# Two graph-attention layers with residual layer norms over 32 graphs, written as one hand-synchronised five-engine software pipeline

A Trainium2 kernel in raw Bass, reviewed for correctness before it was run.

## The reference

~~~python
import numpy as np
import jax
import jax.numpy as jnp
def _softmax(x, axis=-1):
    return jax.nn.softmax(x, axis=axis)
def _gelu(x):
    return jax.nn.gelu(x, approximate=True)
def _silu(x):
    return jax.nn.silu(x)
def _sigmoid(x):
    return jax.nn.sigmoid(x)
def _layernorm(x, axis=-1, eps=1e-05):
    m = jnp.mean(x, axis=axis, keepdims=True)
    v = jnp.var(x, axis=axis, keepdims=True)
    return (x - m) / jnp.sqrt(v + eps)
def _scatter_add(tgt, idx, src, axis=0):
    return tgt.at[idx].add(src)
def _segment_sum(src, seg, n):
    return jax.ops.segment_sum(src, seg, n)
kernel_name = 'mk_adj_resnorm_d2_adj_r2_bcf7e0'
def setup_inputs(seed: int=0):
    np.random.seed(seed)
    _w = jnp.asarray
    def _rec_inputs():
        import jax
        import jax.numpy as jnp
        _gk = jax.random.key(seed)
        x = 7.22e-05 + 1 * jax.random.normal(jax.random.fold_in(_gk, 1), (32, 256, 256), jnp.float32)
        _a = jax.random.bernoulli(jax.random.fold_in(_gk, 2), 0.015625, (32, 256, 256))
        _a = jnp.logical_or(_a, jnp.swapaxes(_a, -1, -2))
        _a = jnp.logical_or(_a, jnp.eye(256, dtype=bool))
        _af = _a.astype(jnp.float32)
        _af = _af * jax.random.uniform(jax.random.fold_in(_gk, 3), (32, 256, 256), jnp.float32, 0.05, 1)
        adj = _af
        return (x, adj)
    x, adj = _rec_inputs()
    def _L0_gnn_setup():
        import jax, jax.numpy as jnp
        import numpy as np
        B, N, D = (8, 1024, 256)
        key = jax.random.key(seed)
        ks = jax.random.split(key, 8)
        scale = 0.5 / np.sqrt(D)
        x = jax.random.normal(ks[0], (B, N, D), dtype=jnp.float32)
        adj = jax.random.uniform(ks[1], (B, N, N), dtype=jnp.float32)
        Wq_w = jax.random.normal(ks[2], (D, D), dtype=jnp.float32) * scale
        Wk_w = jax.random.normal(ks[3], (D, D), dtype=jnp.float32) * scale
        Wv_w = jax.random.normal(ks[4], (D, D), dtype=jnp.float32) * scale
        Wq_b = jnp.zeros((D,), dtype=jnp.float32)
        Wk_b = jnp.zeros((D,), dtype=jnp.float32)
        Wv_b = jnp.zeros((D,), dtype=jnp.float32)
        return {'x': x, 'adj': adj, 'Wq_w': Wq_w, 'Wq_b': Wq_b, 'Wk_w': Wk_w, 'Wk_b': Wk_b, 'Wv_w': Wv_w, 'Wv_b': Wv_b}
    _L0_gnn_all = _L0_gnn_setup()
    _L0_gnn_in = {k: v for k, v in _L0_gnn_all.items() if k in ('Wq_w', 'Wq_b', 'Wk_w', 'Wk_b', 'Wv_w', 'Wv_b')}
    del _L0_gnn_all
    def _L1_gnn_setup():
        import jax, jax.numpy as jnp
        import numpy as np
        EMBED_DIM = 256
        NUM_HEADS = 8
        HEAD_DIM = EMBED_DIM // NUM_HEADS
        SCALE = HEAD_DIM ** (-0.5)
        B, S = (16, 512)
        key = jax.random.key(seed)
        ks = jax.random.split(key, 12)
        init = lambda k, shape: jax.random.normal(k, shape, dtype=jnp.float32) * EMBED_DIM ** (-0.5)
        return {'x': jax.random.normal(ks[0], (B, S, EMBED_DIM), dtype=jnp.float32), 'adj_matrix': jax.random.uniform(ks[1], (B, S, S), dtype=jnp.float32), 'bond_matrix': jax.random.uniform(ks[2], (B, S, S), dtype=jnp.float32), 'Wq': init(ks[3], (EMBED_DIM, EMBED_DIM)), 'bq': jnp.zeros((EMBED_DIM,), jnp.float32), 'Wk': init(ks[4], (EMBED_DIM, EMBED_DIM)), 'bk': jnp.zeros((EMBED_DIM,), jnp.float32), 'Wv': init(ks[5], (EMBED_DIM, EMBED_DIM)), 'bv': jnp.zeros((EMBED_DIM,), jnp.float32), 'Wo': init(ks[6], (EMBED_DIM, EMBED_DIM)), 'bo': jnp.zeros((EMBED_DIM,), jnp.float32), 'seq_len': S}
    _L1_gnn_all = _L1_gnn_setup()
    _L1_gnn_in = {k: v for k, v in _L1_gnn_all.items() if k in ('Wq', 'bq', 'Wk', 'bk', 'Wv', 'bv', 'Wo', 'bo')}
    del _L1_gnn_all
    return {'x': x, 'adj': adj, 'L0_gnn_Wq_w': _L0_gnn_in['Wq_w'], 'L0_gnn_Wq_b': _L0_gnn_in['Wq_b'], 'L0_gnn_Wk_w': _L0_gnn_in['Wk_w'], 'L0_gnn_Wk_b': _L0_gnn_in['Wk_b'], 'L0_gnn_Wv_w': _L0_gnn_in['Wv_w'], 'L0_gnn_Wv_b': _L0_gnn_in['Wv_b'], 'L1_gnn_Wq': _L1_gnn_in['Wq'], 'L1_gnn_bq': _L1_gnn_in['bq'], 'L1_gnn_Wk': _L1_gnn_in['Wk'], 'L1_gnn_bk': _L1_gnn_in['bk'], 'L1_gnn_Wv': _L1_gnn_in['Wv'], 'L1_gnn_bv': _L1_gnn_in['bv'], 'L1_gnn_Wo': _L1_gnn_in['Wo'], 'L1_gnn_bo': _L1_gnn_in['bo']}
def reference(x, adj, L0_gnn_Wq_w, L0_gnn_Wq_b, L0_gnn_Wk_w, L0_gnn_Wk_b, L0_gnn_Wv_w, L0_gnn_Wv_b, L1_gnn_Wq, L1_gnn_bq, L1_gnn_Wk, L1_gnn_bk, L1_gnn_Wv, L1_gnn_bv, L1_gnn_Wo, L1_gnn_bo):
    import jax
    import jax.numpy as jnp
    def _L0_gnn_ref(x, adj, Wq_w, Wq_b, Wk_w, Wk_b, Wv_w, Wv_b):
        import jax, jax.numpy as jnp
        import numpy as np
        B, N, D = (8, 1024, 256)
        query = jnp.einsum('bnd,od->bno', x, Wq_w) + Wq_b
        keyt = jnp.einsum('bnd,od->bno', x, Wk_w) + Wk_b
        value = jnp.einsum('bnd,od->bno', x, Wv_w) + Wv_b
        weight = jnp.einsum('bqd,bkd->bqk', query, keyt)
        weight = adj * jnp.exp(weight)
        weight = weight / jnp.sum(weight, axis=2, keepdims=True)
        return jnp.einsum('bqk,bkd->bqd', weight, value)
    def _L1_gnn_ref(x, adj_matrix, bond_matrix, Wq, bq, Wk, bk, Wv, bv, Wo, bo, seq_len):
        import jax, jax.numpy as jnp
        import numpy as np
        EMBED_DIM = 256
        NUM_HEADS = 8
        HEAD_DIM = EMBED_DIM // NUM_HEADS
        SCALE = HEAD_DIM ** (-0.5)
        B, S = (16, 512)
        b = x.shape[0]
        def proj(W, bias):
            y = jnp.einsum('bse,fe->bsf', x, W) + bias
            return y.reshape(b, seq_len, NUM_HEADS, HEAD_DIM).transpose(0, 2, 1, 3)
        q, k, v = (proj(Wq, bq), proj(Wk, bk), proj(Wv, bv))
        scores = jnp.einsum('bhqd,bhkd->bhqk', q, k) * SCALE
        mask = (adj_matrix + bond_matrix)[:, None, :, :]
        scores = scores * mask
        attn = jax.nn.softmax(scores, axis=-1)
        ctx = jnp.einsum('bhqk,bhkd->bhqd', attn, v)
        ctx = ctx.transpose(0, 2, 1, 3).reshape(b, seq_len, EMBED_DIM)
        return jnp.einsum('bse,fe->bsf', ctx, Wo) + bo
    x = _layernorm(x + _L0_gnn_ref(x, adj, L0_gnn_Wq_w, L0_gnn_Wq_b, L0_gnn_Wk_w, L0_gnn_Wk_b, L0_gnn_Wv_w, L0_gnn_Wv_b), axis=-1)
    x = _layernorm(x + _L1_gnn_ref(x, adj, adj, L1_gnn_Wq, L1_gnn_bq, L1_gnn_Wk, L1_gnn_bk, L1_gnn_Wv, L1_gnn_bv, L1_gnn_Wo, L1_gnn_bo, 256), axis=-1)
    return x
_drawn_inputs = setup_inputs
def setup_inputs(seed=0):
    import zlib
    import numpy as np
    out = dict(_drawn_inputs(seed))
    spreads = {'L0_gnn_Wq_b': (0.0, 0.1),
     'L0_gnn_Wk_b': (0.0, 0.8),
     'L0_gnn_Wv_b': (0.0, 0.1),
     'L1_gnn_bq': (0.0, 0.8),
     'L1_gnn_bk': (0.0, 0.8),
     'L1_gnn_bv': (0.0, 0.1),
     'L1_gnn_bo': (0.0, 0.1)}
    factors = {}
    for name, (base, spread) in spreads.items():
        noise = np.random.default_rng([zlib.crc32(name.encode()), seed]).standard_normal(out[name].shape)
        drawn = base * np.exp(spread * noise) if base else spread * noise
        out[name] = jnp.asarray(drawn.astype(out[name].dtype))
    for name, factor in factors.items():
        out[name] = (out[name] * factor).astype(out[name].dtype)
    return out
~~~

## The kernel

A first version; none has passed the check yet.

The kernel runs both attention layers for 32 graphs in one pass. Step t works on three stages at once: layer 0 of graph t+2, the layer-1 projections of graph t+1, and the layer-1 heads of graph t with the output of graph t-1. Layer 0 folds Wq and Wk into one matrix. Accuracy-critical products split fp32 into high and low float32r parts, and layer 1 stacks those parts along the contraction so that one matmul gives a head's full score. All ordering is by counted semaphores, with peeled first and last steps around a two-step `Fori`.

~~~python
from contextlib import ExitStack
import concourse.bass as bass
from concourse import mybir
F32 = mybir.dt.float32
F32R = mybir.dt.float32r
ALU = mybir.AluOpType
ACT = mybir.ActivationFunctionType
P = 128
B = 32
N = 256
D = 256
C = N // P
HEADS = 8
HD = D // HEADS
GROUPS = 2
PER_GROUP = HEADS // GROUPS
SCALE = 2.0 * float(HD) ** -0.5
EPS = 1e-5
LOWEST = -3.0e38
ACT_PT = (0, 1, 2, 4, 5, 6)
class Graph:
    def __init__(self, loop, offset):
        self.loop, self.offset = loop, offset
        self.parity = offset % 2
        self.peeled = isinstance(loop, int)
    def __add__(self, k):
        return Graph(self.loop, self.offset + k)
    @property
    def valid(self):
        return not self.peeled or 0 <= self.offset < B
    @property
    def index(self):
        return self.offset if self.peeled else self.loop * 2 + self.offset
    def count(self, n=1, k=None):
        k = n if k is None else k
        if self.peeled:
            return self.offset * n + k if self.offset < B else B * n
        return self.loop * (2 * n) + (self.offset * n + k)
    def count_of_parity(self, n=16):
        if self.peeled:
            return (self.offset // 2 + 1) * n
        return self.loop * n + (self.offset // 2 + 1) * n
    @property
    def started(self):
        return not self.peeled or self.offset >= 0
def build(nc, x, adj, wq0, bq0, wk0, bk0, wv0, bv0, wq1, bq1, wk1, bk1, wv1, bv1, wo1, bo1, out):
    ctx = ExitStack()
    with ctx:
        def sb(name, shape, dt=F32):
            return ctx.enter_context(nc.sbuf_tensor(name, [P, *shape], dt))
        def sem(name):
            return ctx.enter_context(nc.semaphore(name))
        weights = {"wq0": wq0, "wk0": wk0, "wv0": wv0, "wq1": wq1, "wk1": wk1, "wv1": wv1, "wo1": wo1}
        natural = {n: sb(n + "_sb", [C, D]) for n in weights}
        split_names = ("m0", "wv0", "wq1", "wk1", "wv1")
        w_hi = {n: sb(n + "_hi", [C, D], F32R) for n in split_names}
        w_lo = {n: sb(n + "_lo", [C, D], F32R) for n in split_names}
        woT = sb("woT", [C, D])
        ident = sb("ident", [P])
        bq0_col, bk0_col, bq1_col, bk1_col, bv1_col = (sb(n, [C]) for n in ("bq0_col", "bk0_col", "bq1_col", "bk1_col", "bv1_col"))
        bv0_row, bo1_row = sb("bv0_row", [D]), sb("bo1_row", [D])
        out_bias = sb("out_bias", [D])
        g_bias = sb("g_bias", [C])
        key_row = sb("key_row", [D])
        key_const = sb("key_const", [1])
        minus_half = sb("minus_half", [C])
        x_sb = [sb(f"x{i}", [C, D]) for i in range(2)]
        adj_front = [sb(f"adj_front{i}", [C, N]) for i in range(2)]
        x_plus = sb("x_plus", [C, D])
        xT_hi, xT_lo = sb("xT_hi", [C, N], F32R), sb("xT_lo", [C, N], F32R)
        g_hi, g_lo = sb("g_hi", [C, N], F32R), sb("g_lo", [C, N], F32R)
        v0_sb = sb("v0_sb", [C, D])
        row_dot = sb("row_dot", [C])
        row_bias = sb("row_bias", [C])
        scratch = sb("scratch", [C, D])
        p0 = sb("p0", [C, N])
        p0m = sb("p0m", [C, N])
        sum0, rsum0 = sb("sum0", [C]), sb("rsum0", [C])
        p0T_sb = sb("p0T_sb", [C, N])
        h0 = sb("h0", [C, D])
        x1 = [sb(f"x1_{i}", [C, D]) for i in range(2)]
        x1T_hi, x1T_lo = sb("x1T_hi", [C, N], F32R), sb("x1T_lo", [C, N], F32R)
        q_parts, k_parts = (sb(n, [2, C, N], F32R) for n in ("q_parts", "k_parts"))
        q_stack = [sb(f"q_stack{i}", [HEADS, N], F32R) for i in range(2)]
        k_stack = [sb(f"k_stack{i}", [HEADS, N], F32R) for i in range(2)]
        v1_sb = [sb(f"v1_{i}", [C, D]) for i in range(2)]
        adj_heads = [sb(f"adj_heads{i}", [C, N]) for i in range(2)]
        masked = [sb(f"masked{i}", [C, N]) for i in range(2)]
        probs = [sb(f"probs{i}", [C, N]) for i in range(2)]
        pT_sb = [sb(f"pT{h}", [C, N]) for h in range(HEADS)]
        row_max = sb("row_max", [HEADS, C])
        neg_max = sb("neg_max", [HEADS, C])
        row_sum = [sb(f"row_sum{i}", [C, HEADS]) for i in range(2)]
        rsum = sb("rsum", [C, HEADS])
        rsum_wide = sb("rsum_wide", [C, D])
        r_sb = sb("r_sb", [GROUPS, N])
        oT_sb = sb("oT_sb", [GROUPS, N])
        x1_plus = [sb(f"x1_plus{i}", [C, D]) for i in range(2)]
        h1 = sb("h1", [C, D])
        out_sb = [sb(f"out{i}", [C, D]) for i in range(2)]
        stats = [sb(f"stats{i}", [C, 6]) for i in range(2)]
        mean_var = [sb(f"mean_var{i}", [C, 2]) for i in range(2)]
        var_eps, rstd, shift, neg_shift = ([sb(f"{n}{i}", [C]) for i in range(2)] for n in ("var_eps", "rstd", "shift", "neg_shift"))
        def bank(name):
            return ctx.enter_context(nc.psum_tensor(name, [P, 2, 256], F32))
        score_ps = [bank(f"score_ps{i}") for i in range(2)]
        pT_ps = [bank(f"pT_ps{i}") for i in range(2)]
        oT_ps = bank("oT_ps")
        work = [bank(f"work{i}") for i in range(3)]
        xT_ps, v0_ps, k_ps, p0T_ps = [work[0]] * 4
        g_ps, q_ps, r_ps, y_ps = [work[1]] * 4
        x1T_ps, s0_ps, v1_ps, a0_ps = [work[2]] * 4
        x_landed, adjf_landed, adjh_landed = ([sem(f"{n}{i}") for i in range(2)] for n in ("x_landed", "adjf_landed", "adjh_landed"))
        q_stacked, k_stacked, out_stored = ([sem(f"{n}{i}") for i in range(2)] for n in ("q_stacked", "k_stacked", "out_stored"))
        weights_landed, ident_zero, consts_made = sem("weights_landed"), sem("ident_zero"), sem("consts_made")
        setup_ps_full, setup_hi, setup_copied = sem("setup_ps_full"), sem("setup_hi"), sem("setup_copied")
        xT_full, g_full, v0_full, s0_full, p0T_full, a0_full = (sem(n + "_full") for n in ("xT", "g", "v0", "s0", "p0T", "a0"))
        x1T_full, q_full, k_full, v1_full = (sem(n + "_full") for n in ("x1T", "q", "k", "v1"))
        score_full, pT_full, oT_full, r_full, y_full = (sem(n + "_full") for n in ("score", "pT", "oT", "r", "y"))
        xT_hi_done, xT_lo_done, g_hi_done, g_lo_done, v0_done = (sem(n + "_done") for n in ("xT_hi", "xT_lo", "g_hi", "g_lo", "v0"))
        row_dot_done, row_bias_done, p0_done, p0m_done, rsum0_done, p0T_done, h0_done = (
            sem(n + "_done") for n in ("row_dot", "row_bias", "p0", "p0m", "rsum0", "p0T", "h0"))
        x_plus_done, x1_done, x1_plus_done = sem("x_plus_done"), sem("x1_done"), sem("x1_plus_done")
        x1T_hi_done, x1T_lo_done, q_hi_done, q_lo_done, k_hi_done, k_lo_done, v1_done = (
            sem(n + "_done") for n in ("x1T_hi", "x1T_lo", "q_hi", "q_lo", "k_hi", "k_lo", "v1"))
        masked_done, neg_max_done, probs_done = sem("masked_done"), sem("neg_max_done"), sem("probs_done")
        pT_by_act, pT_by_dve = sem("pT_by_act"), sem("pT_by_dve")
        rsum_wide_done = sem("rsum_wide_done")
        rsum_done, r_done, oT_done, h1_done = sem("rsum_done"), sem("r_done"), sem("oT_done"), sem("h1_done")
        stats_done, mean_var_done, norm_chain = ([sem(f"{n}{i}") for i in range(2)] for n in ("stats_done", "mean_var_done", "norm_chain"))
        out_done = sem("out_done")
        f32 = lambda ap: ap.bitcast(F32)
        n_act = len(ACT_PT)
        n_dve = HEADS - n_act
        block = ctx.enter_context(nc.Block())
        SETUP = [*split_names, "wo1", "cols", "rows", "out_bias"]
        FIRST_LOOPED, PAIRS = 1, (B - 4) // 2
        def pipeline(eng, step):
            for t in range(-2, FIRST_LOOPED):
                step(Graph(0, t))
            with eng.Fori(0, PAIRS) as loop:
                for u in range(2):
                    step(Graph(loop, FIRST_LOOPED + u))
            for t in range(FIRST_LOOPED + 2 * PAIRS, B + 1):
                step(Graph(0, t))
        SETUP_LOADS = 7 + 5 + 2
        act_pt_before = [sum(1 for a in ACT_PT if a < h) for h in range(HEADS + 1)]
        @block.sync
        def _(sp):
            for n, w in weights.items():
                sp.dma_start(natural[n][:], w.rearrange("(c p) d -> p c d", p=P)).then_inc(weights_landed, 16)
            def load_x(g):
                sp.dma_start(x_sb[g.parity][:], x[g.index].rearrange("(c p) d -> p c d", p=P)).then_inc(x_landed[g.parity], 16)
            def load_adj(g, tiles, landed):
                sp.dma_start(tiles[g.parity][:], adj[g.index].rearrange("(c p) d -> p c d", p=P)).then_inc(landed[g.parity], 16)
            load_x(Graph(0, 0))
            load_adj(Graph(0, 0), adj_front, adjf_landed)
            with nc.allow_non_contiguous_dma(reason="a few hundred bias values, once"):
                for tile, b in ((bq0_col, bq0), (bk0_col, bk0), (bq1_col, bq1), (bk1_col, bk1), (bv1_col, bv1)):
                    sp.dma_start(tile[:], b.rearrange("(c p) -> p c", p=P)).then_inc(weights_landed, 16)
                for tile, b in ((bv0_row, bv0), (bo1_row, bo1)):
                    sp.dma_start(tile[:], b.rearrange("(a d) -> a d", a=1).to_broadcast([P, D])).then_inc(weights_landed, 16)
            def stack(parts, stacks, order, stacked, g):
                for c, part in enumerate(order):
                    for r in range(PER_GROUP):
                        sp.dma_start(f32(stacks[g.parity][HD * c:HD * c + HD, r:HEADS:PER_GROUP, :]),
                                     f32(parts[HD * r:HD * r + HD, part, :, :])).then_inc(stacked[g.parity], 16)
            def step(t):
                front, mid, tail = t + 2, t + 1, t + (-1)
                nxt = front + 1
                if nxt.valid:
                    if (nxt + (-2)).started:
                        sp.wait_ge(xT_full, (nxt + (-2)).count())
                        sp.nop(nofuse=True)
                        sp.wait_ge(row_dot_done, (nxt + (-2)).count(C))
                        sp.wait_ge(x_plus_done, (nxt + (-2)).count())
                    sp.nop(nofuse=True)
                    load_x(nxt)
                    if (nxt + (-2)).started:
                        sp.wait_ge(p0m_done, (nxt + (-2)).count(C))
                    sp.nop(nofuse=True)
                    load_adj(nxt, adj_front, adjf_landed)
                if mid.valid:
                    if (mid + (-2)).started:
                        sp.wait_ge(masked_done, (mid + (-2)).count(HEADS * C))
                    sp.nop(nofuse=True)
                    load_adj(mid, adj_heads, adjh_landed)
                    if (mid + (-2)).started:
                        sp.wait_ge(score_full, (mid + (-2)).count(HEADS))
                    sp.wait_ge(q_lo_done, mid.count(C))
                    sp.nop(nofuse=True)
                    stack(q_parts, q_stack, (0, 1, 0, 1), q_stacked, mid)
                    sp.wait_ge(k_lo_done, mid.count(C))
                    sp.nop(nofuse=True)
                    stack(k_parts, k_stack, (0, 1, 1, 0), k_stacked, mid)
                if tail.valid:
                    sp.wait_ge(out_done, tail.count())
                    sp.nop(nofuse=True)
                    sp.dma_start(out[tail.index].rearrange("(c p) d -> p c d", p=P), out_sb[tail.parity][:]).then_inc(out_stored[tail.parity], 16)
            pipeline(sp, step)
            for i in range(2):
                sp.wait_ge(out_stored[i], 16 * (B // 2))
        @block.gpsimd
        def _(pool):
            nc.gpsimd.memset(ident[:], 0.0).then_inc(ident_zero, 1)
            nc.gpsimd.memset(minus_half[:], -0.5).then_inc(consts_made, 1)
            pool.wait_ge(ident_zero, 1)
            nc.gpsimd.affine_select(out=ident[:], in_=ident[:], compare_op=ALU.not_equal, fill=1.0, base=0,
                                    pattern=[[-1, P]], channel_multiplier=1).then_inc(consts_made, 1)
            pool.wait_ge(consts_made, 2)
            pool.wait_ge(weights_landed, 16 * SETUP_LOADS)
            def layer_norm(i, g, h, result, signal):
                pool.wait_ge(mean_var_done[i], g.count(C))
                pool.nop(nofuse=True)
                nc.gpsimd.tensor_scalar(var_eps[i][:], mean_var[i][:, :, 1], 1.0, EPS, ALU.mult, ALU.add).then_inc(norm_chain[i], 1)
                pool.wait_ge(norm_chain[i], g.count(4, 1))
                nc.gpsimd.tensor_tensor(rstd[i][:], var_eps[i][:], minus_half[:], ALU.pow).then_inc(norm_chain[i], 1)
                pool.wait_ge(norm_chain[i], g.count(4, 2))
                nc.gpsimd.tensor_tensor(shift[i][:], mean_var[i][:, :, 0], rstd[i][:], ALU.mult).then_inc(norm_chain[i], 1)
                pool.wait_ge(norm_chain[i], g.count(4, 3))
                pool.nop(nofuse=True)
                nc.gpsimd.tensor_scalar(neg_shift[i][:], shift[i][:], -1.0, 0.0, ALU.mult, ALU.add).then_inc(norm_chain[i], 1)
                pool.wait_ge(norm_chain[i], g.count(4, 4))
                pool.nop(nofuse=True)
                for c in range(C):
                    last = nc.gpsimd.tensor_scalar(result[:, c, :], h[:, c, :], rstd[i][:, c:c + 1], neg_shift[i][:, c:c + 1],
                                                   ALU.mult, ALU.add)
                last.then_inc(signal, 1)
            def step(t):
                front, mid, tail = t + 2, t + 1, t + (-1)
                if mid.valid:
                    if (mid + (-2)).started:
                        pool.wait_ge(x1_plus_done, (mid + (-2)).count())
                        pool.wait_ge(x1T_full, (mid + (-2)).count())
                    layer_norm(0, mid, h0, x1[mid.parity], x1_done)
                if front.valid:
                    pool.wait_ge(x_landed[front.parity], front.count_of_parity())
                    if (front + (-1)).started:
                        pool.wait_ge(h0_done, (front + (-1)).count(C))
                    for c in range(C):
                        last = nc.gpsimd.tensor_tensor(x_plus[:, c, :], x_sb[front.parity][:, c, :], bv0_row[:], ALU.add)
                    last.then_inc(x_plus_done, 1)
                if t.valid:
                    if t.peeled and t.offset == 0:
                        pool.wait_ge(setup_copied, len(SETUP))
                    pool.wait_ge(x1_done, t.count())
                    if (t + (-2)).started:
                        pool.wait_ge(h1_done, (t + (-2)).count(C))
                    for c in range(C):
                        last = nc.gpsimd.tensor_tensor(x1_plus[t.parity][:, c, :], x1[t.parity][:, c, :], out_bias[:], ALU.add)
                    last.then_inc(x1_plus_done, 1)
                if tail.valid:
                    pool.wait_ge(rsum_done, tail.count())
                    if (tail + (-1)).started:
                        pool.wait_ge(r_full, (tail + (-1)).count())
                    pool.nop(nofuse=True)
                    nc.gpsimd.tensor_scalar(rsum_wide[:].rearrange("p c (h d) -> p (c h) d", d=HD),
                                            rsum[:].rearrange("p c h -> p (c h)").unsqueeze(2).to_broadcast([P, C * HEADS, HD]),
                                            1.0, 0.0, ALU.mult, ALU.add).then_inc(rsum_wide_done, 1)
                    if (tail + (-2)).started:
                        pool.wait_ge(out_stored[tail.parity], (tail + (-2)).count_of_parity())
                    layer_norm(1, tail, h1, out_sb[tail.parity], out_done)
            pipeline(pool, step)
        @block.tensor
        def _(pe):
            def three_passes(dst, lhs, rhs, lhs_cols, rhs_cols=slice(0, D)):
                terms = [(lhs[a][:, k, lhs_cols], rhs[b][:, k, rhs_cols]) for k in range(C) for a, b in ((0, 0), (0, 1), (1, 0))]
                for n, (left, right) in enumerate(terms):
                    mm = nc.tensor.matmul(dst, left, right, start=(n == 0), stop=(n == len(terms) - 1))
                return mm
            def transposes(dst, src):
                for a in range(C):
                    for c in range(C):
                        mm = nc.tensor.transpose(dst[:, a, c * P:(c + 1) * P], src[:, c, a * P:(a + 1) * P], ident[:])
                return mm
            pe.wait_ge(consts_made, 2)
            pe.wait_ge(weights_landed, 16 * SETUP_LOADS)
            for i, name in enumerate(SETUP):
                ps = work[i % len(work)]
                if i >= 3:
                    pe.wait_ge(setup_copied, i - 2)
                if name == "m0":
                    for a in range(C):
                        for k in range(C):
                            mm = nc.tensor.matmul(ps[:, a, :], natural["wq0"][:, k, a * P:(a + 1) * P], natural["wk0"][:, k, :],
                                                  start=(k == 0), stop=(k == C - 1))
                elif name == "cols":
                    for a in range(C):
                        for k in range(C):
                            nc.tensor.matmul(ps[:, 0, a:a + 1], natural["wk0"][:, k, a * P:(a + 1) * P], bq0_col[:, k:k + 1],
                                             start=(k == 0), stop=(k == C - 1))
                    for k in range(C):
                        mm = nc.tensor.matmul(ps[:, 0, C:C + 1], bq0_col[:, k:k + 1].to_broadcast([P, P]), bk0_col[:, k:k + 1],
                                              start=(k == 0), stop=(k == C - 1))
                elif name == "rows":
                    for k in range(C):
                        mm = nc.tensor.matmul(ps[:, 0, :], bk0_col[:, k:k + 1].to_broadcast([P, P]), natural["wq0"][:, k, :],
                                              start=(k == 0), stop=(k == C - 1))
                elif name == "out_bias":
                    pe.wait_ge(setup_copied, SETUP.index("wo1") + 1)
                    for k in range(C):
                        mm = nc.tensor.matmul(ps[:, 0, :], bv1_col[:, k:k + 1].to_broadcast([P, P]), woT[:, k, :],
                                              start=(k == 0), stop=(k == C - 1))
                else:
                    mm = transposes(ps, natural[name])
                mm.then_inc(setup_ps_full, 1)
            pe.wait_ge(setup_copied, len(SETUP))
            def transpose_head(g, h):
                pe.wait_ge(probs_done, g.count(HEADS * C, (h + 1) * C))
                before, hb = (g, h - 2) if h >= 2 else (g + (-1), h + HEADS - 2)
                if before.started:
                    if hb in ACT_PT:
                        pe.wait_ge(pT_by_act, before.count(n_act, act_pt_before[hb + 1]))
                    else:
                        pe.wait_ge(pT_by_dve, before.count(n_dve, hb + 1 - act_pt_before[hb + 1]))
                transposes(pT_ps[h % 2], probs[h % 2]).then_inc(pT_full, 1)
            def attend(g, group):
                last = (group + 1) * PER_GROUP
                pe.wait_ge(pT_by_act, g.count(n_act, act_pt_before[last]))
                if last > act_pt_before[last]:
                    pe.wait_ge(pT_by_dve, g.count(n_dve, last - act_pt_before[last]))
                if group == 0:
                    pe.wait_ge(v1_done, g.count())
                    if (g + (-1)).started:
                        pe.wait_ge(oT_done, (g + (-1)).count())
                for k in range(C):
                    for r in range(PER_GROUP):
                        h = group * PER_GROUP + r
                        mm = nc.tensor.matmul(oT_ps[HD * r:HD * r + HD, group, :], v1_sb[g.parity][:, k, h * HD:(h + 1) * HD],
                                              pT_sb[h][:, k, :], start=(k == 0), stop=(k == C - 1), tile_position=(0, HD * r))
                mm.then_inc(oT_full, 1)
            def step(t):
                front, mid, tail = t + 2, t + 1, t + (-1)
                def scores(s):
                    if s == 0:
                        pe.wait_ge(q_stacked[t.parity], t.count_of_parity(16 * 16))
                        pe.wait_ge(k_stacked[t.parity], t.count_of_parity(16 * 16))
                    before, hb = (t, s - 2) if s >= 2 else (t + (-1), s + HEADS - 2)
                    if before.started:
                        pe.wait_ge(masked_done, before.count(HEADS * C, (hb + 1) * C))
                    for c in range(C):
                        mm = nc.tensor.matmul(score_ps[s % 2][:, c, :], q_stack[t.parity][:, s, c * P:(c + 1) * P],
                                              k_stack[t.parity][:, s, :], start=True, stop=True)
                    mm.then_inc(score_full, 1)
                def front_xT():
                    pe.wait_ge(x_landed[front.parity], front.count_of_parity())
                    if (front + (-1)).started:
                        pe.wait_ge(p0T_done, (front + (-1)).count())
                    transposes(xT_ps, x_sb[front.parity]).then_inc(xT_full, 1)
                def front_g():
                    pe.wait_ge(xT_lo_done, front.count())
                    if (front + (-4)).started:
                        pe.wait_ge(h1_done, (front + (-4)).count(C))
                    for a in range(C):
                        mm = three_passes(g_ps[:, a, :], (w_hi["m0"], w_lo["m0"]), (xT_hi, xT_lo), slice(a * P, (a + 1) * P))
                    mm.then_inc(g_full, 1)
                def mid_x1T():
                    pe.wait_ge(x1_done, mid.count())
                    transposes(x1T_ps, x1[mid.parity]).then_inc(x1T_full, 1)
                def front_v0():
                    pe.wait_ge(xT_lo_done, front.count())
                    for a in range(C):
                        mm = three_passes(v0_ps[:, a, :], (xT_hi, xT_lo), (w_hi["wv0"], w_lo["wv0"]), slice(a * P, (a + 1) * P))
                    mm.then_inc(v0_full, 1)
                def mid_q():
                    pe.wait_ge(x1T_lo_done, mid.count())
                    pe.wait_ge(g_lo_done, front.count(C))
                    for a in range(C):
                        mm = three_passes(q_ps[:, a, :], (w_hi["wq1"], w_lo["wq1"]), (x1T_hi, x1T_lo), slice(a * P, (a + 1) * P))
                    mm.then_inc(q_full, 1)
                def front_s0():
                    pe.wait_ge(g_lo_done, front.count(C))
                    if (mid).started:
                        pe.wait_ge(x1T_lo_done, mid.count())
                    for c in range(C):
                        mm = three_passes(s0_ps[:, c, :], (g_hi, g_lo), (xT_hi, xT_lo), slice(c * P, (c + 1) * P))
                    mm.then_inc(s0_full, 1)
                def mid_k():
                    pe.wait_ge(v0_done, front.count())
                    for a in range(C):
                        mm = three_passes(k_ps[:, a, :], (w_hi["wk1"], w_lo["wk1"]), (x1T_hi, x1T_lo), slice(a * P, (a + 1) * P))
                    mm.then_inc(k_full, 1)
                def tail_r():
                    pe.wait_ge(rsum_wide_done, tail.count())
                    pe.wait_ge(q_lo_done, mid.count(C))
                    for gr in range(GROUPS):
                        for c in range(C):
                            mm = nc.tensor.transpose(
                                r_ps[:, gr, c * P:(c + 1) * P],
                                rsum_wide[:, c, gr * P:(gr + 1) * P], ident[:])
                    mm.then_inc(r_full, 1)
                def mid_v1():
                    if front.started:
                        pe.wait_ge(p0_done, front.count(C))
                    for a in range(C):
                        mm = three_passes(v1_ps[:, a, :], (x1T_hi, x1T_lo), (w_hi["wv1"], w_lo["wv1"]), slice(a * P, (a + 1) * P))
                    mm.then_inc(v1_full, 1)
                def front_p0T():
                    pe.wait_ge(p0m_done, front.count(C))
                    if mid.started:
                        pe.wait_ge(k_lo_done, mid.count(C))
                    transposes(p0T_ps, p0m).then_inc(p0T_full, 1)
                def tail_y():
                    pe.wait_ge(oT_done, tail.count())
                    for c in range(C):
                        for k in range(C):
                            mm = nc.tensor.matmul(y_ps[:, c, :], oT_sb[:, k, c * P:(c + 1) * P], woT[:, k, :],
                                                  start=(k == 0), stop=(k == C - 1))
                    mm.then_inc(y_full, 1)
                def front_a0():
                    pe.wait_ge(p0T_done, front.count())
                    if mid.started:
                        pe.wait_ge(v1_done, mid.count())
                    for c in range(C):
                        for k in range(C):
                            mm = nc.tensor.matmul(a0_ps[:, c, :], p0T_sb[:, k, c * P:(c + 1) * P], v0_sb[:, k, :],
                                                  start=(k == 0), stop=(k == C - 1))
                    mm.then_inc(a0_full, 1)
                for s in range(HEADS):
                    if t.valid:
                        scores(s)
                    if s == 0 and front.valid:
                        front_xT()
                    if s == 1 and front.valid:
                        front_g()
                    if s == 2 and mid.valid:
                        mid_x1T()
                    if s == 3 and mid.valid:
                        mid_q()
                    if s == 4 and mid.valid:
                        mid_k()
                    if s == 5 and mid.valid:
                        mid_v1()
                    if s == 6 and tail.valid:
                        tail_y()
                    if s == 7 and front.valid:
                        front_a0()
                    if s >= 1 and t.valid:
                        transpose_head(t, s - 1)
                    if s == 0 and tail.valid:
                        transpose_head(tail, HEADS - 1)
                    if s == 1 and tail.valid:
                        attend(tail, 1)
                    if s == 2 and front.valid:
                        front_v0()
                    if s == 3 and front.valid:
                        front_s0()
                    if s == 4 and tail.valid:
                        tail_r()
                    if s == 5 and front.valid:
                        front_p0T()
                    if s == 6 and t.valid:
                        attend(t, 0)
            pipeline(pe, step)
        @block.scalar
        def _(act):
            for i, name in enumerate(split_names):
                act.wait_ge(setup_ps_full, i + 1)
                nc.scalar.copy(w_hi[name][:], work[i % len(work)][:]).then_inc(setup_hi, 1)
            act.wait_ge(setup_copied, len(SETUP))
            def head_exp(g, h):
                for c in range(C):
                    act.wait_ge(neg_max_done, g.count(HEADS, h + 1))
                    if c == 0:
                        before, hb = (g, h - 2) if h >= 2 else (g + (-1), h + HEADS - 2)
                        if before.started:
                            act.wait_ge(pT_full, before.count(HEADS, hb + 1))
                        if h == 0 and (g + (-2)).started:
                            act.wait_ge(rsum_done, (g + (-2)).count())
                    nc.scalar.activation(probs[h % 2][:, c, :], masked[h % 2][:, c, :], ACT.Exp, bias=neg_max[:, h, c:c + 1],
                                         scale=SCALE, accum_out=row_sum[g.parity][:, c, h:h + 1]).then_inc(probs_done, 1)
            def copy_pT(g, h):
                if h not in ACT_PT:
                    return
                act.wait_ge(pT_full, g.count(HEADS, h + 1))
                nc.scalar.copy(pT_sb[h][:], pT_ps[h % 2][:]).then_inc(pT_by_act, 1)
            def step(t):
                front, mid, tail = t + 2, t + 1, t + (-1)
                for s in range(HEADS):
                    if t.valid:
                        head_exp(t, s)
                    if s == 0 and front.valid:
                        act.wait_ge(xT_full, front.count())
                        nc.scalar.copy(xT_hi[:], xT_ps[:]).then_inc(xT_hi_done, 1)
                    if s == 1 and front.valid:
                        act.wait_ge(g_full, front.count())
                        for a in range(C):
                            nc.scalar.activation(g_hi[:, a, :], g_ps[:, a, :], ACT.Identity, bias=g_bias[:, a:a + 1]).then_inc(g_hi_done, 1)
                    if s == 2 and mid.valid:
                        act.wait_ge(x1T_full, mid.count())
                        nc.scalar.copy(x1T_hi[:], x1T_ps[:]).then_inc(x1T_hi_done, 1)
                    if s == 3 and mid.valid:
                        act.wait_ge(q_full, mid.count())
                        if (mid + (-1)).started:
                            pm = mid + (-1)
                            act.wait_ge(q_stacked[pm.parity], pm.count_of_parity(16 * 16))
                        for a in range(C):
                            nc.scalar.activation(q_parts[:, 0, a, :], q_ps[:, a, :], ACT.Identity, bias=bq1_col[:, a:a + 1]).then_inc(q_hi_done, 1)
                    if s == 4 and mid.valid:
                        act.wait_ge(k_full, mid.count())
                        if (mid + (-1)).started:
                            pm = mid + (-1)
                            act.wait_ge(k_stacked[pm.parity], pm.count_of_parity(16 * 16))
                        for a in range(C):
                            nc.scalar.activation(k_parts[:, 0, a, :], k_ps[:, a, :], ACT.Identity, bias=bk1_col[:, a:a + 1]).then_inc(k_hi_done, 1)
                    if s == 5 and mid.valid:
                        act.wait_ge(v1_full, mid.count())
                        nc.scalar.copy(v1_sb[mid.parity][:], v1_ps[:]).then_inc(v1_done, 1)
                    if s >= 1 and t.valid:
                        copy_pT(t, s - 1)
                    if s == 0 and tail.valid:
                        copy_pT(tail, HEADS - 1)
                    if s == 2 and front.valid:
                        act.wait_ge(v0_full, front.count())
                        nc.scalar.copy(v0_sb[:], v0_ps[:]).then_inc(v0_done, 1)
                    if s == 3 and front.valid:
                        act.wait_ge(s0_full, front.count())
                        act.wait_ge(row_bias_done, front.count())
                        for c in range(C):
                            nc.scalar.activation(p0[:, c, :], s0_ps[:, c, :], ACT.Exp, bias=row_bias[:, c:c + 1]).then_inc(p0_done, 1)
                    if s == 4 and tail.valid:
                        act.wait_ge(r_full, tail.count())
                        nc.scalar.copy(r_sb[:], r_ps[:]).then_inc(r_done, 1)
                    if s == 5 and front.valid:
                        act.wait_ge(p0T_full, front.count())
                        nc.scalar.copy(p0T_sb[:], p0T_ps[:]).then_inc(p0T_done, 1)
            pipeline(act, step)
        @block.vector
        def _(dve):
            dve.wait_ge(weights_landed, 16 * SETUP_LOADS)
            for i, name in enumerate(SETUP):
                ps = work[i % len(work)]
                dve.wait_ge(setup_ps_full, i + 1)
                if name in split_names:
                    dve.wait_ge(setup_hi, i + 1)
                    last = nc.vector.tensor_tensor(w_lo[name][:], ps[:], f32(w_hi[name][:]), ALU.subtract)
                elif name == "wo1":
                    last = nc.vector.tensor_copy(woT[:], ps[:])
                elif name == "cols":
                    nc.vector.tensor_copy(g_bias[:], ps[:, 0, 0:C])
                    last = nc.vector.tensor_copy(key_const[:], ps[:, 0, C:C + 1])
                elif name == "rows":
                    last = nc.vector.tensor_copy(key_row[:], ps[:, 0, :])
                else:
                    last = nc.vector.tensor_tensor(out_bias[:], ps[:, 0, :], bo1_row[:], ALU.add)
                last.then_inc(setup_copied, 1)
            dve.wait_ge(setup_copied, len(SETUP))
            def lo_part(lo, ps, hi, bias=None):
                if bias is None:
                    return [nc.vector.tensor_tensor(lo, ps, f32(hi), ALU.subtract)]
                return [nc.vector.scalar_tensor_tensor(out=lo[:, a, :], in0=ps[:, a, :], scalar=bias[:, a:a + 1], in1=f32(hi[:, a, :]),
                                                       op0=ALU.add, op1=ALU.subtract) for a in range(C)]
            def head_mask(g, h):
                dve.wait_ge(score_full, g.count(HEADS, h + 1))
                if h == 0:
                    dve.wait_ge(adjh_landed[g.parity], g.count_of_parity())
                before, hb = (g, h - 2) if h >= 2 else (g + (-1), h + HEADS - 2)
                if before.started:
                    dve.wait_ge(probs_done, before.count(HEADS * C, (hb + 1) * C))
                dve.nop(nofuse=True)
                for c in range(C):
                    nc.vector.tensor_tensor_reduce(masked[h % 2][:, c, :], score_ps[h % 2][:, c, :], adj_heads[g.parity][:, c, :],
                                                   1.0, LOWEST, ALU.mult, ALU.max, row_max[:, h, c:c + 1]).then_inc(masked_done, 1)
                dve.wait_ge(masked_done, g.count(HEADS * C, (h + 1) * C))
                nc.vector.tensor_scalar(neg_max[:, h, :], row_max[:, h, :], -SCALE, None, ALU.mult).then_inc(neg_max_done, 1)
            def copy_pT(g, h):
                if h in ACT_PT:
                    return
                dve.wait_ge(pT_full, g.count(HEADS, h + 1))
                nc.vector.tensor_copy(pT_sb[h][:], pT_ps[h % 2][:]).then_inc(pT_by_dve, 1)
            def residual_stats(i, g, h, ps, scale, plus, signal, norm_done):
                if (g + (-1)).started:
                    dve.wait_ge(norm_done, (g + (-1)).count())
                for c in range(C):
                    if scale is None:
                        nc.vector.tensor_tensor(h[:, c, :], ps[:, c, :], plus[:, c, :], ALU.add).then_inc(signal, 1)
                    else:
                        nc.vector.scalar_tensor_tensor(out=h[:, c, :], in0=ps[:, c, :], scalar=scale[:, c:c + 1], in1=plus[:, c, :],
                                                       op0=ALU.mult, op1=ALU.add).then_inc(signal, 1)
                for c in range(C):
                    dve.wait_ge(signal, g.count(C, c + 1))
                    nc.vector.bn_stats(stats[i][:, c, :], h[:, c, :]).then_inc(stats_done[i], 1)
                for c in range(C):
                    dve.wait_ge(stats_done[i], g.count(C, c + 1))
                    dve.nop(nofuse=True)
                    nc.vector.bn_aggr(mean_var[i][:, c, :], stats[i][:, c, :]).then_inc(mean_var_done[i], 1)
            def step(t):
                front, mid, tail = t + 2, t + 1, t + (-1)
                for s in range(HEADS):
                    if t.valid:
                        head_mask(t, s)
                    if s == 0 and mid.valid:
                        dve.wait_ge(a0_full, mid.count())
                        dve.wait_ge(x_plus_done, mid.count())
                        dve.wait_ge(rsum0_done, mid.count())
                        residual_stats(0, mid, h0, a0_ps, rsum0, x_plus, h0_done, x1_done)
                    if s == 0 and front.valid:
                        dve.wait_ge(xT_full, front.count())
                        dve.wait_ge(xT_hi_done, front.count())
                        lo_part(xT_lo[:], xT_ps[:], xT_hi[:])[-1].then_inc(xT_lo_done, 1)
                    if s == 1 and front.valid:
                        dve.wait_ge(g_hi_done, front.count(C))
                        for op in lo_part(g_lo, g_ps, g_hi, g_bias):
                            op.then_inc(g_lo_done, 1)
                        dve.wait_ge(x_landed[front.parity], front.count_of_parity())
                        if (front + (-1)).started:
                            dve.wait_ge(row_bias_done, (front + (-1)).count())
                        for c in range(C):
                            nc.vector.tensor_tensor_reduce(scratch[:, c, :], x_sb[front.parity][:, c, :], key_row[:], 1.0, 0.0,
                                                           ALU.mult, ALU.add, row_dot[:, c:c + 1]).then_inc(row_dot_done, 1)
                        dve.wait_ge(row_dot_done, front.count(C))
                        if (front + (-1)).started:
                            dve.wait_ge(p0_done, (front + (-1)).count(C))
                        nc.vector.tensor_scalar(row_bias[:], row_dot[:], key_const[:, 0:1], None, ALU.add).then_inc(row_bias_done, 1)
                    if s == 2 and mid.valid:
                        dve.wait_ge(x1T_hi_done, mid.count())
                        lo_part(x1T_lo[:], x1T_ps[:], x1T_hi[:])[-1].then_inc(x1T_lo_done, 1)
                    if s == 3 and mid.valid:
                        dve.wait_ge(q_hi_done, mid.count(C))
                        for op in lo_part(q_parts[:, 1], q_ps, q_parts[:, 0], bq1_col):
                            op.then_inc(q_lo_done, 1)
                    if s == 3 and tail.valid:
                        dve.wait_ge(probs_done, tail.count(HEADS * C))
                        nc.vector.reciprocal(rsum[:], row_sum[tail.parity][:]).then_inc(rsum_done, 1)
                    if s == 4 and front.valid:
                        dve.wait_ge(adjf_landed[front.parity], front.count_of_parity())
                        for c in range(C):
                            dve.wait_ge(p0_done, front.count(C, c + 1))
                            nc.vector.tensor_tensor_reduce(p0m[:, c, :], p0[:, c, :], adj_front[front.parity][:, c, :], 1.0, 0.0,
                                                           ALU.mult, ALU.add, sum0[:, c:c + 1]).then_inc(p0m_done, 1)
                        dve.wait_ge(p0m_done, front.count(C))
                        nc.vector.reciprocal(rsum0[:], sum0[:]).then_inc(rsum0_done, 1)
                    if s == 4 and mid.valid:
                        dve.wait_ge(k_hi_done, mid.count(C))
                        for op in lo_part(k_parts[:, 1], k_ps, k_parts[:, 0], bk1_col):
                            op.then_inc(k_lo_done, 1)
                    if s == 5 and tail.valid:
                        dve.wait_ge(r_done, tail.count())
                        dve.wait_ge(oT_full, tail.count(GROUPS))
                        nc.vector.tensor_tensor(oT_sb[:], oT_ps[:], r_sb[:], ALU.mult).then_inc(oT_done, 1)
                    if s >= 1 and t.valid:
                        copy_pT(t, s - 1)
                    if s == 0 and tail.valid:
                        copy_pT(tail, HEADS - 1)
                    if s == 7 and tail.valid:
                        dve.wait_ge(y_full, tail.count())
                        dve.wait_ge(x1_plus_done, tail.count())
                        residual_stats(1, tail, h1, y_ps, None, x1_plus[tail.parity], h1_done, out_done)
            pipeline(dve, step)
INPUTS = ["x", "adj", "L0_gnn_Wq_w", "L0_gnn_Wq_b", "L0_gnn_Wk_w", "L0_gnn_Wk_b", "L0_gnn_Wv_w", "L0_gnn_Wv_b",
          "L1_gnn_Wq", "L1_gnn_bq", "L1_gnn_Wk", "L1_gnn_bk", "L1_gnn_Wv", "L1_gnn_bv", "L1_gnn_Wo", "L1_gnn_bo"]
def kernel(**inputs):
    import numpy as np
    import concourse.bacc as bacc
    from concourse.bass_utils import run_bass_kernel_spmd
    nc = bacc.Bacc("TRN2", target_bir_lowering=False, num_devices=1)
    arrays, args = {}, []
    for name in INPUTS:
        a = np.ascontiguousarray(inputs[name])
        arrays[f"in_{name}"] = a
        args.append(nc.dram_tensor(f"in_{name}", a.shape, mybir.dt.from_np(a.dtype), kind="ExternalInput").ap())
    out = nc.dram_tensor("out_x", (B, N, D), F32, kind="ExternalOutput").ap()
    build(nc, *args, out)
    r = run_bass_kernel_spmd(nc, [arrays], core_ids=[0])
    return r.results[0]["out_x"]
~~~

## The check

The check is the build for the chip, then a run in the instruction-level simulator with its race detector on. The run must end, and the outputs must be finite and agree with the reference within bounds. The ways it can end:

A. it passes
B. a data race: two accesses to the same memory (SBUF, PSUM or DRAM) that nothing orders, a PSUM bank conflict among them
C. a semaphore race: a wait that different increments can meet, or an increment or clear that is not ordered with a wait and can change what the wait sees
D. deadlock or hang: instructions wait on each other for ever, whether the build finds the cycle, the simulator stops, or the run times out
E. NaN or inf turns up in an output or on the way
F. wrong values: finite, but they differ from the reference by more than the check allows
G. a read of memory that was never written or still holds another tile's data, or an access out of bounds
H. the build refuses the kernel: no space, an operand or instruction that the hardware rules do not allow, or a check of the builder such as low-precision accumulation
I. the chip stops the program with an error

## The review, before the run

**Trip counts.** Peeled steps are t = -2..0, the loop covers 1..28, and 29..32 are peeled again. Inside the loop `started` and `valid` are always true, so the earliest offsets matter.
- At t=1, `front + (-4)`, `t + (-2)` and `tail + (-1)` are all graph -1, and `count` gives -n+n = 0.
- `(tail + (-2)).count_of_parity()` gives (-2//2+1)·16 = 0. No wait is negative.
- The last `nxt` in the loop is 31. Beyond it, `count` clamps to `B * n`, so `mid_q` at t=30 and `tail_r` at t=31 and 32 can be met.

**PSUM.** The eight 2 KiB banks are all used.
- `work[0]` carries xT, v0, k, p0T. The guards are `p0T_done`, `xT_lo_done`, `v0_done` and `k_lo_done`. At t=-2 there is no k. There p0T follows v0's copy through `p0m_done`, because ACT copies v0 before p0.
- `work[1]` carries g, q, r, y. At t=30 there is no g, so q(31) must follow DVE's read of y(28). It waits `x1T_lo_done`, which DVE signals a step after `h1`.
- At t=1, g(3) follows q(1) through `xT_lo_done`. DVE signals that after `q_lo` of the previous step.
- `work[2]` carries x1T, s0, v1, a0. The guards are `x1_done` (after DVE read a0), `x1T_lo_done`, `p0_done` and `v1_done`.
- ACT and DVE never read one bank together: each low part waits for every high part, such as `g_hi_done, front.count(C)`.
- `attend` opens four accumulation groups in one bank, each in its own 32-partition quadrant. The Trainium skill's PSUM page makes the zero region bank × quadrant, so no `start` clears a neighbour's bits.
- `pT_ps` counts hold: heads 3 and 7 go to DVE. `hb + 1 - act_pt_before[hb + 1]` gives 4-3=1 and 8-6=2.

**SBUF reuse.**
- `x_sb` reloads after PE, DVE and Pool have all read it.
- `q_parts` is rewritten after `q_stacked` of the previous graph; `q_stack` is rewritten after `score_full` two graphs back.
- `neg_max` is single. `head_mask` for heads 0 and 1 waits `probs_done` of heads 6 and 7 of the previous graph, so the old biases have been read.
- `rsum`, `r_sb`, `oT_sb`, `p0m` and `p0` have no direct guard. Each is closed by a chain; for example `rsum` goes through `r_done`, `r_full` and `rsum_wide_done`.
- Same-engine read-after-write has waits: `masked_done` before `neg_max`, `stats_done` before `bn_aggr`, and `norm_chain` on Pool.

**DMA semaphores.** `weights_landed` is waited only at 16·14, matching 7+5+2 loads. Each stack adds 16·16 and is waited in whole multiples. The next transfer of one parity starts only after consumers passed the wait.

**Deadlock.** Walking s = 0..7 on PE, ACT and DVE, every wait points to earlier work in the same slot, to an earlier slot or to an earlier step. SP issues the stacks before it waits for `out_done`, so the next step's scores never depend on their own step's output.

**Mathematics.**
- m0 = WqᵀWk, `g_bias` = Wkᵀbq, `key_row` = bkᵀWq and `key_const` = bq·bk reproduce the layer-0 score. Value biases move past the normalised weights correctly.
- Stack orders (0,1,0,1) and (0,1,1,0) give hi·hi + lo·lo + hi·lo + lo·hi.
- `SCALE` carries the 2 from adj+adj.
- Layer-0 scores stay near ±45, so the unshifted exp is finite. The diagonal of adj keeps each sum positive.

**Space.** About 167 KiB per partition and about 72 kernel semaphores.

**Least trust.** `stack` writes the float32r `q_stack` through `f32(...)` on both DMA sides. Bitcasting avoids the cast that the skill's DMA page ties to GpSimd, but a builder could object that a float32r matmul operand was last written as fp32. The fp32 matmul with `tile_position=(0, HD * r)` and Pool's `ALU.pow` come next. The bytes copied were already rounded, so the values are right if the build accepts it.

A 61%, B 8%, C 2%, D 4%, E 2%, F 6%, G 2%, H 14%, I 1%

Forecast: A

## The result

The version passed the check.

## Why

The check passed. No earlier version and no run with a part left out is shown, so the orderings below are read from the code. Every slip named is not run.

**Reused `work` banks, steady state.** Each occupant of a bank waits for the last reader of the one before.
- In `work[0]`, v0 waits `xT_lo_done`, k waits `v0_done`, p0T waits `k_lo_done`, and the next xT waits `p0T_done`.
- In `work[1]`, q waits `g_lo_done`, r waits `q_lo_done`, y waits `oT_done`, and the next g waits `pe.wait_ge(h1_done, (front + (-4)).count(C))`. That graph is the tail of the previous step, which is the right y. `front_g` also waits `xT_lo_done` for the front graph, which DVE signals in this step after its own wait on that `h1_done`, so the pair is ordered twice.

**The `work` banks at the ends.** The direct guards are empty or clamped here, and longer chains hold.
- At t=1, g(3) follows q(1). `h1_done` is waited at 0, but `xT_lo_done` for graph 3 is signalled by DVE after `q_lo` of graph 1 in the previous step.
- At t=31, r(30) follows y(29), and the clamped `q_lo_done` wait proves nothing. `rsum_wide_done` does: Pool signals it after `rsum_done` for graph 30, which DVE issues at s=3 of step 31, after it read y(29) at s=7 of step 30.
- At t=30, k(31) in `work[0]` follows p0T(31) because PE already waited `p0T_done` in `front_a0` at t=29.

**Bank sharing between ACT and DVE.** Every low part waits for the whole high part, for example `dve.wait_ge(g_hi_done, front.count(C))`. A wait for the first half only would let ACT and DVE read one bank together. The Trainium skill's PSUM page calls that a collision.

**Four open groups in `oT_ps`.** Heads of one group write `oT_ps[HD * r:HD * r + HD, group, :]`, one per 32-partition quadrant. Under that page's zero-region rule a `start` cannot clear a neighbour's bits. Group 1's `start` comes after group 0 has finished, and only bits are cleared, so group 0's data stays. Two heads interleaved in one quadrant over k would lose partial sums.

**The stacks.** One graph adds 16 transfers of 16 to a semaphore, and consumers wait `count_of_parity(16 * 16)`, the full 256. ACT does not rewrite `q_parts` until the previous graph's 256 have arrived, and SP refills `q_stack` only after `score_full` two graphs back. Feature a·128 + 32r + d belongs to head 4a + r, and `r:HEADS:PER_GROUP` places it there.

**The float32r copy.** Both sides of the stack DMA are viewed as fp32, so nothing is cast. The skill's DMA page says a float32r destination always casts and that casting needs GpSimd. Without `f32(...)` these SP transfers would fall under that rule.

**Single statistics buffers.** `neg_max` has one copy per head. `head_mask` for head 0 waits `probs_done` through head 6 of the previous graph, and head 1 through head 7. Each old bias has been read before it is replaced.

**Numbers.** Layer-0 q has a spread of about 0.51 and k about 0.94, so a 256-term score has a spread near 7.7. fp32 exp overflows near 88, more than eleven spreads away. The diagonal of `adj` is at least 0.05 and multiplies a positive exp, so no sum is zero. In layer 1 the row maximum is subtracted.

The pass does not show how wide the margin to the bounds is, nor which of the orderings above are tight.

## On a chip

The simulator pass does not settle how the chip rounds float32r or how accurate Pool's `ALU.pow` is there; nothing shown states either. The skill's ScalarE page gives a measured Exp error of up to 165 ULP on inputs in [1,2).

## The review in hindsight

The forecast was right. The deciding step was the bank-by-bank account under "PSUM", together with the listing of cases where a guard is missing, empty or clamped: t=-2, t=1 and t=30. Those are places where the usual wait is absent or does not order the reuse, and the review named a longer chain for each case it listed.

Gaps remain there. k(31) at t=30, whose `v0_done` wait is clamped, is not mentioned. For `tail_r` at t=31 and 32 it said only that the clamped wait "can be met". That answers deadlock but not what keeps r(30) off y(29). The answer was in the code: `rsum_done` at s=3 of the next step on DVE comes after the `h1` read at s=7, and it reaches PE through `rsum_wide_done`.

"Layer-0 scores stay near ±45" was given without arithmetic, although the input scales and bias spreads were printed. The estimate holds up when worked out.

The least-trusted place, the fp32 view of the float32r stacks, was a question for the builder. The pass closed it.

## What to carry to other kernels

In a hand-synchronised pipeline with peeled ends, check each reused buffer twice: once in the steady loop, and once at every step where the usual previous user is absent. A wait whose count is zero there orders nothing, and a clamped one may not cover the reuse at hand, so find the chain that does. When several accumulation groups that each begin with `start` are open in one PSUM bank, give each its own 32-partition quadrant. Make a DMA consumer wait for the full total of all its transfers, and check that no later transfer on that semaphore can start before the wait has passed or those transfers are known to have landed.
